# A change to a kernel

A Trainium2 kernel in raw Bass. Each change is traced through the code before it is run; then its result is given, and at the end why.

## The inputs

From the reference program:

~~~python
kernel_name = 'mk_cond_resid_d2_seqx_r2_f8fc12'
~~~

The reference program's inputs, by name, type and shape:

~~~text
x: float32 [4, 1024, 512]
cond_2048: float32 [4, 1024]
L0_cond_W_in: float32 [2048, 512]
L0_cond_W_conv: float32 [1024, 1, 4]
L0_cond_b_conv: float32 [1024]
L0_cond_ln_g: float32 [1024]
L0_cond_ln_b: float32 [1024]
L0_cond_W_xproj: float32 [48, 1024]
L0_cond_W_dt: float32 [16, 16]
L0_cond_b_dt: float32 [16]
L0_cond_A_log: float32 [16]
L0_cond_D: float32 [1024]
L0_cond_W_out: float32 [512, 1024]
L1_cond_q_weight: float32 [512, 512]
L1_cond_k_weight: float32 [512, 512]
L1_cond_v_weight: float32 [512, 512]
L1_cond_w_weight: float32 [512, 512]
L1_cond_u_weight: float32 [512, 512]
~~~

## The kernel

This version passes the check below. Parts that the changes do not touch are left out, as marked.

~~~python
from contextlib import ExitStack
import numpy as np
import concourse.bass as bass
from concourse import mybir
f32 = mybir.dt.float32
f32r = mybir.dt.float32r
bf16 = mybir.dt.bfloat16
ALU = mybir.AluOpType
ACT = mybir.ActivationFunctionType
P = 128
BATCH, SEQ, MODEL, INNER, STATES, TAPS = 4, 1024, 512, 1024, 16, 4
HEADS = 16
HD = MODEL // HEADS
NM, NQ, NK, NH = INNER // P, SEQ // P, MODEL // P, SEQ // 512
HALF = INNER // 2
START = 2
def start_counts(engine, semaphores):
    for s in semaphores:
        engine.sem_inc(s, START)
def pre_phase(nc, I, Xp, Xn, Bp, Ad, Cm):
    with ExitStack() as ctx:
        sb = lambda n, s, d=f32: ctx.enter_context(nc.sbuf_tensor("a_" + n, s, d))
# ... lines 23 to 29 stand in the diff
        ln_g = sb("ln_g", [P, INNER]); ln_b = sb("ln_b", [P, INNER])
        w_xp = sb("w_xp", [P, NM, 3 * STATES]); w_dt = sb("w_dt", [STATES, 64])
        b_dt = sb("b_dt", [STATES, 1]); a_log = sb("a_log", [STATES, 1]); neg_a = sb("neg_a", [STATES, 1])
        ident = sb("ident", [P, P]); idle = sb("idle", [P, 1])
        padded = sb("padded", [P, 2, TAPS - 1 + SEQ]); acc = sb("acc", [P, 2, SEQ]); xc_t = sb("xc_t", [P, NM, SEQ])
        stats = sb("stats", [P, 2, 6]); mv = sb("mv", [P, 2]); var_eps = sb("var_eps", [P, 1]); std = sb("std", [P, 1])
        rstd = sb("rstd", [P, 2]); nmr = sb("nmr", [P, 2])
        xn0 = sb("xn0", [P, 2, INNER]); xg = sb("xg", [P, 2, INNER]); xn = sb("xn", [P, 4, INNER])
        x1 = sb("x1", [P, 4, INNER], bf16); r1 = sb("r1", [P, 2, INNER]); x2 = sb("x2", [P, 2, INNER], bf16); x3 = sb("x3", [P, 2, INNER], bf16)
        square = sb("square", [P, INNER]); sumsq = sb("sumsq", [P, NQ])
        xn_t = sb("xn_t", [P, 2, NM, P]); xproj = sb("xproj", [P, NQ, 3 * STATES])
        ssm = sb("ssm", [P, NQ]); root = sb("root", [P, NQ]); geq = sb("geq", [P, NQ]); nrm = sb("nrm", [P, NQ])
        bd = sb("bd", [P, NQ, STATES]); b1 = sb("b1", [P, NQ, STATES], bf16); br1 = sb("br1", [P, NQ, STATES]); b2 = sb("b2", [P, NQ, STATES], bf16); b3 = sb("b3", [P, NQ, STATES], bf16)
        c_t = sb("c_t", [STATES, SEQ]); dt_t = sb("dt_t", [STATES, SEQ]); th = sb("th", [STATES, SEQ]); ad = sb("ad", [STATES, SEQ])
        pa = [pb(f"pa{i}", [P, 1024]) for i in range(2)]
        pt = pb("pt", [P, 1024]); px = pb("px", [P, 512])
        consts = sem("consts"); const_c = sem("const_c"); x_in = sem("x_in"); s_xr = sem("s_xr"); s_ev = sem("s_ev"); s_tap = sem("s_tap"); s_conv = sem("s_conv"); s_xc = sem("s_xc")
        s_tp = sem("s_tp"); s_dv = sem("s_dv"); s_sd = sem("s_sd"); s_nmr = sem("s_nmr"); s_xn0 = sem("s_xn0"); s_xg = sem("s_xg"); s_xn = sem("s_xn")
        s_x1 = sem("s_x1"); s_ss = sem("s_ss"); s_r1 = sem("s_r1"); s_x2 = sem("s_x2"); s_x3 = sem("s_x3"); s_tb = sem("s_tb"); s_xnt = sem("s_xnt"); s_xp = sem("s_xp"); s_xe = sem("s_xe")
        o_x1 = [sem(f"o_x1{i}") for i in range(4)]; o_xn = [sem(f"o_xn{i}") for i in range(4)]
        o_x2 = [sem(f"o_x2{i}") for i in range(2)]; o_x3 = [sem(f"o_x3{i}") for i in range(2)]
        s_t3 = sem("s_t3"); s_c3 = sem("s_c3"); s_mm3 = sem("s_mm3"); s_th = sem("s_th"); s_ad = sem("s_ad"); s_rt = sem("s_rt"); s_v3 = sem("s_v3"); s_b1 = sem("s_b1"); o_3 = sem("o_3")
        with nc.Block() as block:
            @block.sync
            def _(sp):
                start_counts(sp, sems)
                for dst, src in ((w_in[:], I["w_in_t"][:, 0:INNER].rearrange("(k p) n -> p k n", p=P)),
                                 (w_conv[:], I["w_conv"].rearrange("(m p) o j -> p m (o j)", p=P)),
                                 (b_conv[:], I["b_conv"].rearrange("(m p) -> p m", p=P)),
                                 (ln_g[:], I["ln_g"].rearrange("(o n) -> o n", o=1).to_broadcast([P, INNER])),
                                 (ln_b[:], I["ln_b"].rearrange("(o n) -> o n", o=1).to_broadcast([P, INNER])),
                                 (w_xp[:], I["w_xproj_t"].rearrange("(m p) n -> p m n", p=P)),
                                 (w_dt[:], I["w_dt_t"]), (b_dt[:], I["b_dt"].rearrange("(p o) -> p o", o=1)), (a_log[:], I["a_log"].rearrange("(p o) -> p o", o=1)),
                                 (ident[:], I["ident"])):
                    sp.dma_start(dst, src, allow_slow_non_contiguous=True).then_inc(consts, 16)
                sp.wait_ge(consts, START + 160)
# ... lines 66 to 71 left out
            def _(act):
                act.wait_ge(consts, START + 160)
                nc.scalar.activation(neg_a[:], a_log[:], ACT.Tanh).then_inc(s_th, 1)
        with nc.Block() as block:
            @block.sync
            def _(sp):
                with sp.Fori(0, BATCH) as b:
                    sp.wait_ge(s_xr, START + b * NM)
                    sp.wait_ge(s_ev, START + b * NM)
                    sp.dma_start(x_t[:], I["x_t"][bass.ds(b, 1)].rearrange("o (k p) t -> p (o k) t", p=P)).then_inc(x_in, 16)
                    sp.dma_start(temb[:], I["t_emb"][bass.ds(b, 1)].rearrange("o (m p) -> p (o m)", p=P), allow_slow_non_contiguous=True).then_inc(x_in, 16)
                    xp_b = Xp.rearrange("(i h b) (t c) -> b i t h c", i=3, h=2, c=HALF)[bass.ds(b, 1)].rearrange("o i t h c -> i (o t) h c")
                    def parts(s):
                        q = s - 1
                        if 0 <= q < NQ:
                            sp.wait_ge(s_xn, START + b * NQ + q + 1)
                            sp.wait_ge(s_x1, START + b * NQ + q + 1)
                            sp.dma_start(Xn[bass.ds(b, 1)].rearrange("o t c -> (o t) c")[q * P:(q + 1) * P, :], xn[:, q % 4, :]).then_inc(o_xn[q % 4], 16)
# ... lines 90 to 98 left out
                    bp = Bp[:, bass.ds(b, 1)].rearrange("i o (q p) d -> i p (o q) d", p=P)
# ... lines 100 to 112 left out
            def _(pe):
                with pe.Fori(0, BATCH) as b:
                    pe.wait_ge(x_in, START + b * 32 + 32)
                    for m in range(NM):
# ... lines 117 to 121 left out
                        for h in range(NH):
                            for k in range(NK):
                                mm = nc.tensor.matmul(pa[m % 2][:, h * 512:h * 512 + 512], w_in[:, k, m * P:(m + 1) * P], x_t[:, k, h * 512:h * 512 + 512], start=(k == 0), stop=(k == NK - 1))
                        mm.then_inc(s_xr, 1)
                    pe.wait_ge(s_xc, START + b * NM + NM)
                    for s in range(NQ + 3):
                        if s < NQ:
                            if s >= 2:
                                pe.wait_ge(s_xn0, START + b * NQ + s - 1)
                            for m in range(NM):
                                mm = nc.tensor.transpose(pa[s % 2][:, m * P:(m + 1) * P], xc_t[:, m, s * P:(s + 1) * P], ident[:])
                            mm.then_inc(s_tp, 1)
                        q = s - 2
                        if 0 <= q < NQ:
# ... lines 136 to 138 left out
                            for m in range(NM):
                                mm = nc.tensor.transpose(pt[:, m * P:(m + 1) * P], xn[:, q % 4, m * P:(m + 1) * P], ident[:])
                            mm.then_inc(s_tb, 1)
                        q = s - 3
                        if 0 <= q < NQ:
# ... lines 144 to 146 left out
                            for m in range(NM):
                                mm = nc.tensor.matmul(px[:, 0:3 * STATES], xn_t[:, q % 2, m, :], w_xp[:, m, :], start=(m == 0), stop=(m == NM - 1))
                            mm.then_inc(s_xp, 1)
                    pe.wait_ge(s_xe, START + b * NQ + NQ)
                    for j in range(2):
                        for q in range(NQ):
                            mm = nc.tensor.transpose(pa[j][0:STATES, q * P:(q + 1) * P], xproj[:, q, (j + 1) * STATES:(j + 2) * STATES], ident[:])
                        mm.then_inc(s_t3, 1)
                    pe.wait_ge(s_c3, START + b * 2 + 2)
                    for h in range(NH):
                        mm = nc.tensor.matmul(pt[0:64, h * 512:h * 512 + 512], w_dt[:], dt_t[:, h * 512:h * 512 + 512], start=True, stop=True)
# ... lines 158 to 226 left out
            def _(dve):
                with dve.Fori(0, BATCH) as b:
                    for m in range(NM):
                        dve.wait_ge(s_tap, START + b * NM + m + 1)
                        for j in range(TAPS - 1):
                            if j:
                                dve.wait_ge(s_conv, START + b * (3 * NM) + 3 * m + j)
                            nc.vector.scalar_tensor_tensor(out=acc[:, m % 2, :], in0=padded[:, m % 2, j:j + SEQ], scalar=w_conv[:, m, j:j + 1], in1=acc[:, m % 2, :],
                                                           op0=ALU.mult, op1=ALU.add).then_inc(s_conv, 1)
                    for s in range(NQ + 3):
                        if s < NQ:
                            dve.wait_ge(s_tp, START + b * NQ + s + 1)
# ... lines 239 to 264 left out
                        if 0 <= q < NQ:
                            dve.wait_ge(s_x1, START + b * NQ + q + 1)
# ... lines 267 to 270 left out
                            nc.vector.tensor_copy(out=xn_t[:, q % 2], in_=pt[:].rearrange("p (m t) -> p m t", m=NM)).then_inc(s_xnt, 1)
# ... lines 272 to 283 left out
                    nc.vector.tensor_tensor(out=bd[:], in0=xproj[:, :, 0:STATES], in1=nrm[:].rearrange("p (q o) -> p q o", o=1).to_broadcast([P, NQ, STATES]), op=ALU.mult).then_inc(s_v3, 1)
                    dve.wait_ge(s_v3, START + b * 5 + 5)
                    nc.vector.tensor_copy(out=b1[:], in_=bd[:]).then_inc(s_b1, 1)
                    dve.wait_ge(s_b1, START + b * 3 + 1)
                    nc.vector.tensor_tensor(out=br1[:], in0=bd[:], in1=b1[:], op=ALU.subtract).then_inc(const_c, 1)
                    dve.wait_ge(const_c, START + b + 2)
                    nc.vector.tensor_copy(out=b2[:], in_=br1[:]).then_inc(s_b1, 1)
                    dve.wait_ge(s_b1, START + b * 3 + 2)
# ... lines 292 to 304 stand in the diff
        pb = lambda n, s, d: ctx.enter_context(nc.psum_tensor("b_" + n, s, d))
        sems = []
        def sem(n):
            sems.append(ctx.enter_context(nc.semaphore("b_" + n)))
            return sems[-1]
        bd_all = sb("bd_all", [K, SEQ * STATES], bf16)
        decay_all = sb("decay_all", [128, SEQ], f32)
        c_all = sb("c_all", [128, SEQ], f32)
        mask_b = sb("mask_b", [K, 128], f32)
        mask_c = sb("mask_c", [128, T, 32], f32)
        x_moving = sb("x_moving", [K, 2, T * HALF], bf16)
        b_weights = sb("b_weights", [K, 2, T, 128], bf16)
        c_weights = sb("c_weights", [128, 2, T, 32], f32)
        decay = sb("decay", [128, 2, T], f32)
        z = sb("z", [128, HALF], f32)
# ... lines 320 to 327 stand in the diff
        bx_ready = sem("bx_ready")
        z_ready = sem("z_ready")
        h_ready = sem("h_ready")
        read = sem("read")
        y_free = sem("y_free")
        y_out = [sem(f"y_out{i}") for i in range(2)]
        with nc.Block() as block:
# ... lines 335 to 342 stand in the diff
                row = 0
                for part, copies in ((0, 3), (1, 2), (2, 1)):
# ... lines 345 to 351 stand in the diff
                nc.vector.memset(h[:, RING - 1, :], 0.0).then_inc(zeros_ready, 1)
                nc.vector.memset(c_weights[:, 1, T - 1, :], 0.0).then_inc(zeros_ready, 1)
            @block.tensor
            def _(pe):
                pe.wait_ge(zeros_ready, START + 3)
                nc.tensor.matmul(y_psum[0][:], zeros[:, 0:128], zeros[:], start=True, stop=True).then_inc(read, AHEAD)
                nc.tensor.matmul(y_psum[1][:], zeros[:, 0:128], zeros[:], start=True, stop=True).then_inc(y_free, 1)
        with nc.Block() as block:
            @block.sync
            def _(sp):
                with sp.Fori(0, LOOPS) as it:
                    for i in range(2):
                        sp.wait_ge(read, START + it * STEPS + (AHEAD - 15 if i == 0 else AHEAD + 1))
                        t0 = it * STEPS + i * T
# ... lines 366 to 371 stand in the diff
                    for i in range(2):
                        t0 = it * STEPS + i * T
                        pool.wait_ge(read, START + it * STEPS + (AHEAD - 15 if i == 0 else AHEAD + 1))
                        bd = bd_all[:, bass.ds(t0 * STATES, T * STATES)].rearrange("k (t o d) -> k t o d", o=1, d=STATES).to_broadcast([K, T, 8, STATES])
                        mb = mask_b[:].rearrange("k (o r d) -> k o r d", o=1, d=STATES).to_broadcast([K, T, 8, STATES])
                        nc.gpsimd.tensor_tensor(out=b_weights[:, i].rearrange("k t (r d) -> k t r d", d=STATES), in0=bd, in1=mb, op=ALU.mult).then_inc(w_ready[i], 1)
                        cc = c_all[:, bass.ds(t0, T)].rearrange("p (t o) -> p t o", o=1).to_broadcast([128, T, 32])
                        nc.gpsimd.tensor_tensor(out=c_weights[:, i], in0=cc, in1=mask_c[:], op=ALU.mult).then_inc(w_ready[i], 1)
                        nc.gpsimd.tensor_copy(out=decay[:, i], in_=decay_all[:, bass.ds(t0, T)]).then_inc(w_ready[i], 1)
            @block.tensor
            def _(pe):
                def readout(it, u):
                    i, tt = (u // T) % 2, u % T
                    pe.wait_ge(h_ready, START + it * (2 * STEPS) + 2 * (u + 1))
                    if u % 4 == 0:
                        pe.wait_ge(y_free, START + it * (STEPS // 4) + u // 4)
# ... lines 388 to 391 left out
                with pe.Fori(0, LOOPS) as it:
                    for u in range(STEPS):
                        i, tt = u // T, u % T
                        if tt == 0:
                            pe.wait_ge(x_in[i], START + it * 48 + 48)
                            pe.wait_ge(w_ready[i], START + it * 3 + 3)
                        if u == 0 or u == 1:
                            pe.wait_ge(h_ready, START + it * (2 * STEPS) + 2 * max(u - 1, 0))
                        else:
# ... lines 401 to 406 stand in the diff
                for j in range(4):
                    m = nc.tensor.matmul(y_psum[1][32 * j:32 * j + 32, 0:128], c_weights[:, 1, T - 1, :],
                                         h[:, RING - 1, 128 * j:128 * j + 128], start=False, stop=True, skip_group_check=True)
                m.then_inc(read, 1)
            @block.vector
            def _(dve):
                HW = HALF // 2
                with dve.Fori(0, LOOPS) as it:
                    for u in range(STEPS):
# ... lines 416 to 418 left out
                        dve.wait_ge(bx_ready, START + it * STEPS + (u + 1))
                        for g in range(2):
                            c = slice(g * HW, (g + 1) * HW)
                            dve.wait_ge(h_ready, START + it * (2 * STEPS) + (2 * u - 1 + g if 2 * u - 1 + g > 0 else g * 0))
                            nc.vector.scalar_tensor_tensor(out=z[:, c], in0=h[:, (u - 1) % RING, c], scalar=decay[:, i, tt:tt + 1], in1=bx[u % 2][:, c],
                                                           op0=ALU.mult, op1=ALU.add).then_inc(z_ready, 1)
                        dve.wait_ge(read, START + it * STEPS + (AHEAD + u - 2))
                        for g in range(2):
                            c = slice(g * HW, (g + 1) * HW)
                            dve.wait_ge(z_ready, START + it * (2 * STEPS) + (2 * u + 1 + g))
# ... lines 429 to 431 left out
            def _(act):
                with act.Fori(0, LOOPS) as it:
                    for q in range(STEPS // 4):
                        i = (4 * q) // T
                        act.wait_ge(read, START + it * STEPS + (AHEAD + 4 * q + 5))
                        if (4 * q) % T == 0:
                            act.wait_ge(y_out[i], START + it * 64)
                        nc.scalar.copy(y_stage[:, i, q % (T // 4), :], y_psum[q % 2][:, 0:128]).then_inc(y_free, 1)
                        if (4 * q + 4) % T == 0:
                            act.wait_ge(y_free, START + it * (STEPS // 4) + (q + 2))
# ... lines 442 to 450 stand in the diff
        sems = []
# ... lines 452 to 480 stand in the diff
                            sp.wait_ge(s_t2, START + b * NQ + max(q - 1, 0))
                            if q >= 4:
# ... lines 483 to 488 stand in the diff
                            sp.wait_ge(s_x1, START + b * NQ + q + 1)
                            sp.dma_start(X1[bass.ds(b, 1)].rearrange("o t c -> (o t) c")[q * P:(q + 1) * P, :], x1[:, q % 2, :]).then_inc(o_x1[q % 2], 16)
                for i in range(2):
                    sp.wait_ge(o_x1[i], START + 64 * BATCH)
# ... lines 493 to 513 stand in the diff
                            pe.wait_ge(s_cp, START + b * NQ + q + 1)
                            pe.wait_ge(s_x1, START + b * NQ + max(q - 1, 0))
                            for m in range(NM):
                                mm = nc.tensor.matmul(po[q % 2][:], yg_t[:, q % 2, m, :], w_out[:, m, :], start=(m == 0), stop=(m == NM - 1))
                            mm.then_inc(s_o, 1)
            @block.scalar
# ... lines 520 to 535 stand in the diff
                    for q in range(NQ):
                        pool.wait_ge(y_in[q % 2], START + b * (16 * NQ) + 32 * (q // 2 + 1))
                        nc.gpsimd.tensor_tensor(out=xn[:, q % 2, :], in0=xn[:, q % 2, :], in1=d_row[:], op=ALU.mult).then_inc(s_dx, 1)
            @block.vector
            def _(dve):
                with dve.Fori(0, BATCH) as b:
                    for s in range(NQ + 2):
                        q = s
                        if q < NQ:
                            dve.wait_ge(s_dx, START + b * NQ + q + 1)
# ... lines 546 to 552 stand in the diff
                        if q >= 0:
                            dve.wait_ge(s_o, START + b * NQ + q + 1)
                            dve.wait_ge(x_in[q % 4], START + b * 32 + 16 * (q // 4 + 1))
                            dve.wait_ge(o_x1[q % 2], START + b * 64 + 16 * (q // 2))
                            nc.vector.tensor_tensor(out=x1[:, q % 2, :], in0=x[:, q % 4, :], in1=po[q % 2][:], op=ALU.add).then_inc(s_x1, 1)
def proj_phase(nc, I, X1, QK, V, X2, WDC):
    NP = 2 * NK
    STEPS = NQ + NP
    with ExitStack() as ctx:
        sb = lambda n, s, d=f32: ctx.enter_context(nc.sbuf_tensor("d_" + n, s, d))
        pb = lambda n, s, d=f32: ctx.enter_context(nc.psum_tensor("d_" + n, s, d))
        sems = []
        def sem(n):
            sems.append(ctx.enter_context(nc.semaphore("d_" + n)))
            return sems[-1]
        mats = "qkvwu"
        w = {j: sb("w_" + j, [P, NK, MODEL]) for j in mats}
        ident = sb("ident", [P, P])
        v_rows = sb("v_rows", [P, BATCH, MODEL]); u_row = sb("u_row", [P, MODEL]); s1_row = sb("s1_row", [P, MODEL])
        qk = sb("qk", [P, 2 * NK * BATCH]); qk_col = sb("qk_col", [P, NK * BATCH]); idle = sb("idle", [P, 1])
        pt = pb("pt", [P, MODEL]); pv = pb("pv", [P, MODEL]); pvt = pb("pvt", [P, MODEL]); psk = pb("psk", [P, MODEL])
        pqk = [pb(f"pqk{i}", [P, SEQ]) for i in range(2)]
        consts = sem("consts"); styles = sem("styles"); act_setup = sem("act_setup"); sums = sem("sums"); dve_setup = sem("dve_setup"); rows_in = sem("rows_in"); row_in = sem("row_in")
        x_in = [sem(f"x_in{i}") for i in range(NQ)]
        s_xs = sem("s_xs"); s_st = sem("s_st"); s_mv = sem("s_mv"); s_ve = sem("s_ve"); s_sd = sem("s_sd"); s_nm = sem("s_nm"); s_xl = sem("s_xl")
        s_tp = sem("s_tp"); s_xt = sem("s_xt"); s_pv = sem("s_pv"); s_v = sem("s_v"); s_vt = sem("s_vt"); s_vc = sem("s_vc"); s_sk = sem("s_sk"); s_x2 = sem("s_x2"); s_wu = sem("s_wu")
        s_qk = sem("s_qk"); s_qf = sem("s_qf"); s_hi = sem("s_hi"); s_lo = sem("s_lo")
        o_v = [sem(f"o_v{i}") for i in range(2)]; o_x2 = [sem(f"o_x2{i}") for i in range(2)]; o_qk = [sem(f"o_qk{i}") for i in range(2)]
        def load_rows(sp, n):
            sp.dma_start(s1_row[:], I["t_emb"][bass.ds(n, 1), 0:MODEL].to_broadcast([P, MODEL])).then_inc(row_in, 16)
            sp.dma_start(u_row[:], WDC[2, bass.ds(n, 1), :].to_broadcast([P, MODEL])).then_inc(row_in, 16)
        with ExitStack() as setup:
            tb = lambda n, s: setup.enter_context(nc.sbuf_tensor("d_" + n, s, f32))
            w2 = [tb(f"w2_{j}", [P, NK, MODEL]) for j in mats]
            s_col = tb("s_col", [P, 2 * NK, BATCH]); ssq = tb("ssq", [P, 2 * NK, BATCH])
            rows = tb("rows", [BATCH, 3, MODEL]); s2_rows = tb("s2_rows", [BATCH, MODEL])
            with nc.Block() as block:
                @block.sync
                def _(sp):
                    start_counts(sp, sems)
                    for b in range(BATCH):
                        sp.dma_start(s_col[:, :, b], I["t_emb"][b].rearrange("(m p) -> p m", p=P), allow_slow_non_contiguous=True).then_inc(styles, 16)
                    sp.dma_start(s2_rows[:], I["t_emb"][:, MODEL:2 * MODEL]).then_inc(styles, 16)
                    sp.dma_start(ident[:], I["ident"]).then_inc(styles, 16)
                    for n, j in enumerate(mats):
                        if n:
                            sp.wait_ge(consts, START + 16 * n)
                        sp.dma_start(w[j][:], I[j + "_t"].rearrange("(k p) n -> p k n", p=P)).then_inc(consts, 16)
# ... lines 601 to 603 left out
                    for b in range(BATCH):
                        sp.dma_start(v_rows[:, b, :], WDC[0, b:b + 1, :].to_broadcast([P, MODEL])).then_inc(rows_in, 16)
# ... lines 606 to 608 left out
                def _(act):
                    act.wait_ge(styles, START + 16 * (BATCH + 2))
                    nc.scalar.activation(ssq[:], s_col[:], ACT.Square).then_inc(act_setup, 1)
                    for n, j in enumerate(mats):
                        act.wait_ge(consts, START + 16 * (n + 1))
# ... lines 614 to 618 left out
                def _(pe):
                    for n, j in enumerate(mats):
                        pe.wait_ge(act_setup, START + n + 2)
                        if n < 2:
                            for ot in range(NK):
                                for k in range(NK):
                                    c = (n * NK + ot) * BATCH
                                    mm = nc.tensor.matmul(pt[:, c:c + BATCH], w2[n][:, k, ot * P:(ot + 1) * P], ssq[:, k, :], start=(k == 0), stop=(k == NK - 1))
                        else:
                            for k in range(NK):
                                mm = nc.tensor.matmul((pv, pvt, psk)[n - 2][0:BATCH, :], ssq[:, (0 if n == 2 else NK) + k, :], w2[n][:, k, :], start=(k == 0), stop=(k == NK - 1))
# ... lines 630 to 707 left out
        with nc.Block() as block:
            @block.sync
            def _(sp):
                def body(b, ahead):
# ... lines 712 to 714 left out
                    for s in range(STEPS + 1):
# ... lines 716 to 726 left out
                        if e >= 0:
                            ot, j = e // 2, e % 2
                            for part, t, s_t in ((0, hi, s_hi), (1, lo, s_lo)):
                                sp.wait_ge(s_t, START + b * NP + e + 1)
                                dst = QK[2 * j + part].rearrange("b (t p) s -> b t p s", p=P)[bass.ds(b, 1)].rearrange("o t p s -> (o t) p s")[ot]
# ... lines 732 to 744 left out
            def _(pe):
                def body(b, ahead):
                    for s in range(STEPS):
                        q = s
                        if q < NQ:
                            pe.wait_ge(s_xl, START + b * NQ + q + 1)
                            pe.wait_ge(s_xt, START + b * NQ + q)
                            for k in range(NK):
                                mm = nc.tensor.transpose(pt[:, k * P:(k + 1) * P], xl[:, q, k * P:(k + 1) * P], ident[:])
                            mm.then_inc(s_tp, 1)
                        q = s - 1
                        if 0 <= q < NQ:
                            pe.wait_ge(s_xt, START + b * NQ + q + 1)
                            pe.wait_ge(s_v, START + b * NQ + q)
                            for k in range(NK):
                                mm = nc.tensor.matmul(pv[:], xl_t[:, k, q * P:(q + 1) * P], w["v"][:, k, :], start=(k == 0), stop=(k == NK - 1))
                            mm.then_inc(s_pv, 1)
                        q = s - 2
                        if 0 <= q < NQ:
                            pe.wait_ge(s_v, START + b * NQ + q + 1)
                            pe.wait_ge(s_vc, START + b * NQ + q)
                            for k in range(NK):
                                mm = nc.tensor.transpose(pvt[:, k * P:(k + 1) * P], v[:, q % 2, k * P:(k + 1) * P], ident[:])
                            mm.then_inc(s_vt, 1)
                        q = s - 3
                        if 0 <= q < NQ:
# ... lines 771 to 774 left out
                            for k in range(NK):
                                mm = nc.tensor.matmul(psk[:], v_t[:, k, :], wu_b[:, k, :], start=(k == 0), stop=(k == NK - 1))
                            mm.then_inc(s_sk, 1)
                        e = s - NQ
                        if e >= 0:
                            ot, j = e // 2, e % 2
                            pe.wait_ge(s_qf, START + b * NP + max(e - 1, 0))
                            for h in range(NH):
                                for k in range(NK):
                                    mm = nc.tensor.matmul(pqk[e % 2][:, h * 512:h * 512 + 512], w["qk"[j]][:, k, ot * P:(ot + 1) * P], xl_t[:, k, h * 512:h * 512 + 512], start=(k == 0), stop=(k == NK - 1))
# ... lines 785 to 845 left out
def attention_phase(nc, I, QK, V, OT):
    GROUP = P // HD
    NGROUPS = BATCH * HEADS // GROUP
# ... lines 849 to 852 left out
    STEPS = NH * NQ
    HALFQ = SEQ // NH
    PIECES = 4
    RING = 3
# ... lines 857 to 861 left out
    with ExitStack() as ctx:
        sb = lambda n, s, d=f32: ctx.enter_context(nc.sbuf_tensor("e_" + n, s, d))
        pb = lambda n, s, d=f32: ctx.enter_context(nc.psum_tensor("e_" + n, s, d))
        sems = []
        def sem(n):
            sems.append(ctx.enter_context(nc.semaphore("e_" + n)))
            return sems[-1]
# ... lines 869 to 871 left out
        ident = sb("ident", [P, P]); ones = sb("ones", [P, HD])
# ... lines 873 to 878 left out
        consts = sem("consts"); cleared = sem("cleared")
# ... lines 880 to 884 left out
        o_out = [ctx.enter_context(nc.semaphore(f"e_o_out{i}")) for i in range(NH)]
        LOADS = 7 * 16
        def load(sp, n, i):
            for stack, order in ((qs[i], (0, 0, 1)), (ks[i], (2, 3, 2))):
                for row, part in enumerate(order):
                    src = QK[part].rearrange("b (g h p) s -> (b g) p h s", h=GROUP, p=HD)[bass.ds(n, 1)].rearrange("o p h s -> (o p) h s")
# ... lines 891 to 895 left out
        def max_unit(pe, n, i, turn, u):
            row, half = divmod(u, NH)
# ... lines 898 to 907 left out
        def scores_pair(pe, n, i, s, pair):
            half, kt = divmod(s, NQ)
            pe.wait_ge(exps, START + n * (2 * STEPS) + (2 * s - 1 + pair))
            for j in range(2):
                h = 2 * pair + j
                mm = nc.tensor.matmul(p_exp[pair][:, j, :], ks[i][:, h, kt * P:(kt + 1) * P], qs[i][:, h, half * HALFQ:(half + 1) * HALFQ], start=True, stop=True)
# ... lines 914 to 922 left out
        def products_d(pe, n, i, s):
# ... lines 924 to 926 left out
            for h in range(GROUP):
                mm = nc.tensor.matmul(p_d[HD * h:HD * (h + 1), :], ones[:], probs[:, s % 2, h, :], start=(kt == 0), stop=(kt == NQ - 1), skip_group_check=True)
# ... lines 929 to 1041 left out
        LOOPS = (NGROUPS - 2) // RING
# ... lines 1043 to 1078 left out
def out_phase(nc, I, OT, X2, WDC, out):
    with ExitStack() as ctx:
        sb = lambda n, s, d=f32: ctx.enter_context(nc.sbuf_tensor("f_" + n, s, d))
        sems = []
        def sem(n):
            sems.append(ctx.enter_context(nc.semaphore("f_" + n)))
            return sems[-1]
        w = sb("w", [P, NK, MODEL]); wdc = [sb(f"wdc{i}", [P, MODEL]) for i in range(2)]; wb = [sb(f"wb{i}", [P, NK, MODEL]) for i in range(2)]
        ot = [sb(f"ot{i}", [P, NK, SEQ]) for i in range(2)]; x2 = sb("x2", [P, 4, MODEL]); o = sb("o", [P, 4, MODEL])
        po = [ctx.enter_context(nc.psum_tensor(f"f_po{i}", [P, MODEL], f32)) for i in range(4)]
        consts = sem("consts"); b_in = [sem(f"b_in{i}") for i in range(2)]; x_in = [sem(f"x_in{i}") for i in range(4)]; s_wb = sem("s_wb"); s_o = sem("s_o"); s_x = sem("s_x"); o_out = [sem(f"o_out{i}") for i in range(4)]
        with nc.Block() as block:
            @block.sync
            def _(sp):
                start_counts(sp, sems)
                sp.dma_start(w[:], I["w_t"].rearrange("(k p) n -> p k n", p=P)).then_inc(consts, 16)
                with sp.Fori(0, BATCH // 2) as it:
                    for i in range(2):
                        b = it * 2 + i
                        sp.wait_ge(s_o, START + it * (2 * NQ))
                        sp.dma_start(ot[i][:], OT.rearrange("(b g) p s -> b p g s", b=BATCH)[bass.ds(b, 1)].rearrange("o p g s -> (o p) g s")).then_inc(b_in[i], 16)
                        sp.dma_start(wdc[i][:], WDC[1, bass.ds(b, 1), :].to_broadcast([P, MODEL])).then_inc(b_in[i], 16)
                        for s in range(NQ + 3):
                            q = s
                            if q < NQ:
                                sp.wait_ge(s_x, START + it * (2 * NQ) + i * NQ + max(q - 3, 0))
                                sp.dma_start(x2[:, q % 4, :], X2[bass.ds(b, 1)].rearrange("o t c -> (o t) c")[q * P:(q + 1) * P, :]).then_inc(x_in[q % 4], 16)
                            q = s - 3
                            if q >= 0:
                                sp.wait_ge(s_x, START + it * (2 * NQ) + i * NQ + q + 1)
                                sp.dma_start(out[bass.ds(b, 1)].rearrange("o t c -> (o t) c")[q * P:(q + 1) * P, :], o[:, q % 4, :]).then_inc(o_out[q % 4], 16)
# ... lines 1110 to 1112 left out
            def _(pool):
                pool.wait_ge(consts, START + 16)
                with pool.Fori(0, BATCH // 2) as it:
                    for i in range(2):
                        pool.wait_ge(b_in[i], START + it * 32 + 32)
                        nc.gpsimd.tensor_tensor(out=wb[i][:], in0=w[:], in1=wdc[i][:].rearrange("p (o n) -> p o n", o=1).to_broadcast([P, NK, MODEL]), op=ALU.mult).then_inc(s_wb, 1)
            @block.tensor
            def _(pe):
                with pe.Fori(0, BATCH // 2) as it:
                    for i in range(2):
                        pe.wait_ge(s_wb, START + it * 2 + i + 1)
                        pe.wait_ge(b_in[i], START + it * 32 + 32)
                        for q in range(NQ):
                            pe.wait_ge(s_x, START + it * (2 * NQ) + (i * NQ + q - 3 if i * NQ + q > 3 else 0))
                            for k in range(NK):
                                mm = nc.tensor.matmul(po[q % 4][:], ot[i][:, k, q * P:(q + 1) * P], wb[i][:, k, :], start=(k == 0), stop=(k == NK - 1))
                            mm.then_inc(s_o, 1)
            @block.vector
            def _(dve):
                with dve.Fori(0, BATCH // 2) as it:
                    for i in range(2):
                        for q in range(NQ):
                            dve.wait_ge(s_o, START + it * (2 * NQ) + i * NQ + q + 1)
                            dve.wait_ge(x_in[q % 4], START + it * 64 + i * 32 + 16 * (q // 4 + 1))
                            dve.wait_ge(o_out[q % 4], START + it * 64 + i * 32 + 16 * (q // 4))
                            nc.vector.tensor_tensor(out=o[:, q % 4, :], in0=x2[:, q % 4, :], in1=po[q % 4][:], op=ALU.add).then_inc(s_x, 1)
def build(nc, I, out):
    def scratch(name, shape, dtype=f32):
        return nc.dram_tensor(name, shape, dtype, kind="Internal").ap()
    Xp = scratch("xn_parts", [3 * 2 * BATCH, SEQ * HALF], bf16)
    Xn = scratch("xn_full", [BATCH, SEQ, INNER])
    Bp = scratch("b_parts", [3, BATCH, SEQ, STATES], bf16)
# ... lines 1145 to 1150 stand in the diff
    X2 = scratch("x2_full", [BATCH, SEQ, MODEL])
# ... lines 1152 to 1159 stand in the diff
def kernel(**inputs):
    import concourse.bacc as bacc
    from concourse.bass_utils import run_bass_kernel_spmd
    turned = lambda name: np.ascontiguousarray(np.asarray(inputs[name]).T)
    plain = lambda name: np.ascontiguousarray(inputs[name])
    mask_b = np.zeros((6 * 2 * BATCH, P), np.float32)
    for k in range(mask_b.shape[0]):
        r = k % (2 * BATCH)
        mask_b[k, r * STATES:(r + 1) * STATES] = 1
    mask_c = np.zeros((P, 16, 32), np.float32)
    for p in range(P):
# ... lines 1171 to 1177 stand in the diff
        "b_dt": plain("L0_cond_b_dt"), "a_log": plain("L0_cond_A_log"), "D": plain("L0_cond_D"), "w_out_t": turned("L0_cond_W_out"),
        "ident": np.eye(P, dtype=np.float32), "mask_b": mask_b, "mask_c": mask_c,
    }
    for j in "qkvwu":
        arrays[j + "_t"] = turned(f"L1_cond_{j}_weight")
    nc = bacc.Bacc("TRN2", target_bir_lowering=False, num_devices=1)
    I = {n: nc.dram_tensor(f"in_{n}_dram", a.shape, mybir.dt.from_np(a.dtype), kind="ExternalInput").ap() for n, a in arrays.items()}
    out = nc.dram_tensor("out_dram", (BATCH, SEQ, MODEL), f32, kind="ExternalOutput").ap()
    build(nc, I, out)
    r = run_bass_kernel_spmd(nc, [{f"in_{n}_dram": a for n, a in arrays.items()}], core_ids=[0])
    return r.results[0]["out_dram"]
~~~

## The check

Each version is built for the chip and then run in the instruction-level simulator with its race detector on. The run must end, and the outputs must be finite and agree with the reference within bounds. A version can fail by a data race, a semaphore race, a deadlock, NaN or inf, wrong values, a read of memory that it has not written, or a refusal by the build. The simulator fills memory that was never written with NaN and refuses most reads of bytes that still belong to an earlier tile.

## Change 1, to the kernel above

~~~diff
--- before.py
+++ after.py
@@ -23,7 +23,7 @@
         pb = lambda n, s, d=f32: ctx.enter_context(nc.psum_tensor("a_" + n, s, d))
         sems = []
         def sem(n):
-            sems.append(ctx.enter_context(nc.semaphore("a_" + n)))
+            sems.append(nc.alloc_semaphore(name="a_" + n))
             return sems[-1]
         w_in = sb("w_in", [P, NK, INNER]); x_t = sb("x_t", [P, NK, SEQ])
         temb = sb("temb", [P, NM]); w_conv = sb("w_conv", [P, NM, TAPS]); b_conv = sb("b_conv", [P, NM])
@@ -292,13 +292,19 @@
                     nc.vector.tensor_tensor(out=b3[:], in0=br1[:], in1=b2[:], op=ALU.subtract).then_inc(s_b1, 1)
                     dve.wait_ge(s_th, START + b * 2 + 3)
                     nc.vector.tensor_scalar(out=ad[:], in0=th[:], scalar1=neg_a[:], scalar2=1.0, op0=ALU.mult, op1=ALU.add).then_inc(s_ad, 1)
-def scan_phase(nc, Xp, Bp, Ad, Cm, Y, maskB_d, maskC_d):
+        nc.clear_and_free_semaphores(sems)
+def scan_phase(nc, I, Xp, Bp, Ad, Cm, Y, SG):
     T = 16
     STEPS = 2 * T
     LOOPS = SEQ // STEPS
     ROWS = 2 * BATCH
     K = 6 * ROWS
     RING = 4
+    GC = 256
+    PIECES = [(h, n, k) for h in range(2) for n in range(HALF // GC) for k in range(NK)]
+    PIECE_AT = {4 + c * (STEPS - 4) // len(PIECES): piece for c, piece in enumerate(PIECES)}
+    GATE_AFTER = {STEPS // 8 + 1: 0, STEPS // 4 - 1: 1}
+    assert LOOPS == BATCH * NQ and len(PIECE_AT) == len(PIECES)
     AHEAD = STEPS
     with ExitStack() as ctx:
         sb = lambda n, s, d: ctx.enter_context(nc.sbuf_tensor("b_" + n, s, d))
@@ -320,8 +326,11 @@
         h = sb("h", [128, RING, HALF], f32)
         y_stage = sb("y_stage", [128, 2, T // 4, 128], f32)
         zeros = sb("zeros", [K, HALF], bf16)
+        w_gate = sb("w_gate", [128, NK, INNER], f32); x_tile = sb("x_tile", [128, NK, 128], f32); sg = sb("sg", [128, 2, HALF], f32)
+        gate = [pb(f"gate{i}", [128, HALF], f32) for i in range(2)]
         bx = [pb(f"bx{i}", [128, HALF], f32) for i in range(2)]
         y_psum = [pb(f"y_psum{i}", [128, 512], f32) for i in range(2)]
+        tile_in = sem("tile_in"); gate_ready = sem("gate_ready"); gate_taken = sem("gate_taken"); sg_out = [sem(f"sg_out{i}") for i in range(2)]
         consts_in = sem("consts_in"); zeros_ready = sem("zeros_ready")
         x_in = [sem(f"x_in{i}") for i in range(2)]
         w_ready = [sem(f"w_ready{i}") for i in range(2)]
@@ -335,8 +344,8 @@
             @block.sync
             def _(sp):
                 start_counts(sp, sems)
-                sp.dma_start(mask_b[:], maskB_d).then_inc(consts_in, 16)
-                sp.dma_start(mask_c[:], maskC_d).then_inc(consts_in, 16)
+                sp.dma_start(mask_b[:], I["mask_b"]).then_inc(consts_in, 16)
+                sp.dma_start(mask_c[:], I["mask_c"]).then_inc(consts_in, 16)
                 for half in range(2):
                     sp.dma_start(c_all[64 * half:64 * half + 64, :], Cm).then_inc(consts_in, 16)
                     sp.dma_start(decay_all[64 * half:64 * half + 64, :], Ad).then_inc(consts_in, 16)
@@ -345,7 +354,8 @@
                     for _ in range(2 * copies):
                         sp.dma_start(bd_all[row:row + BATCH, :], Bp[part].rearrange("b t d -> b (t d)")).then_inc(consts_in, 16)
                         row += BATCH
-                sp.wait_ge(consts_in, START + 18 * 16)
+                sp.dma_start(w_gate[:], I["w_in_t"][:, INNER:2 * INNER].rearrange("(k p) n -> p k n", p=128)).then_inc(consts_in, 16)
+                sp.wait_ge(consts_in, START + 19 * 16)
             @block.vector
             def _(dve):
                 nc.vector.memset(zeros[:], 0.0).then_inc(zeros_ready, 1)
@@ -366,6 +376,9 @@
                         for row, parts in ((0, 3), (24, 2), (40, 1)):
                             src = Xp[0:parts * ROWS, bass.ds(t0 * HALF, T * HALF)]
                             sp.dma_start(x_moving[row:row + parts * ROWS, i, :], src).then_inc(x_in[i], 16)
+                        if i == 0:
+                            sp.wait_ge(gate_ready, START + it * 2)
+                            sp.dma_start(x_tile[:], I["x_tiles"][bass.ds(it, 1)].rearrange("o p k t -> (o p) k t")).then_inc(tile_in, 16)
             @block.gpsimd
             def _(pool):
                 with pool.Fori(0, LOOPS) as it:
@@ -401,6 +414,15 @@
                             pe.wait_ge(z_ready, START + it * (2 * STEPS) + 2 * (u - 1))
                         nc.tensor.matmul(bx[u % 2][:], b_weights[:, i, tt, :], x_moving[:, i, tt * HALF:(tt + 1) * HALF],
                                          start=True, stop=True).then_inc(bx_ready, 1)
+                        if u in PIECE_AT:
+                            half, n, k = PIECE_AT[u]
+                            if (half, n, k) == PIECES[0]:
+                                pe.wait_ge(tile_in, START + it * 16 + 16)
+                                pe.wait_ge(gate_taken, START + it * 2)
+                            c = half * HALF + n * GC
+                            mm = nc.tensor.matmul(gate[half][:, n * GC:(n + 1) * GC], x_tile[:, k, :], w_gate[:, k, c:c + GC], start=(k == 0), stop=(k == NK - 1))
+                            if n == HALF // GC - 1 and k == NK - 1:
+                                mm.then_inc(gate_ready, 1)
                         readout(it, u - 1)
                 pe.wait_ge(h_ready, START + LOOPS * 2 * STEPS)
                 u = STEPS - 1
@@ -442,9 +464,17 @@
                             dst = Y[bass.ds(it * STEPS + i * T, T)].rearrange("(q s) r (j c) -> j (s r) q c", s=4, j=4)
                             for j in range(4):
                                 act.dma_start(dst[j], y_stage[32 * j:32 * j + 32, i]).then_inc(y_out[i], 16)
+                        if q in GATE_AFTER:
+                            half = GATE_AFTER[q]
+                            act.wait_ge(gate_ready, START + it * 2 + half + 1)
+                            act.wait_ge(sg_out[half], START + it * 16)
+                            nc.scalar.activation(sg[:, half, :], gate[half][:], ACT.Silu).then_inc(gate_taken, 1)
+                            act.wait_ge(gate_taken, START + it * 2 + half + 1)
+                            act.dma_start(SG[bass.ds(it, 1)].rearrange("o p c -> (o p) c")[:, half * HALF:(half + 1) * HALF], sg[:, half, :]).then_inc(sg_out[half], 16)
                 for i in range(2):
                     act.wait_ge(y_out[i], START + LOOPS * 64)
-def gate_phase(nc, I, Xn, Y, X1):
+                    act.wait_ge(sg_out[i], START + LOOPS * 16)
+def gate_phase(nc, I, Xn, Y, SG, X1):
     with ExitStack() as ctx:
         sb = lambda n, s, d=f32: ctx.enter_context(nc.sbuf_tensor("c_" + n, s, d))
         pb = lambda n, s, d=f32: ctx.enter_context(nc.psum_tensor("c_" + n, s, d))
@@ -452,29 +482,25 @@
         def sem(n):
             sems.append(ctx.enter_context(nc.semaphore("c_" + n)))
             return sems[-1]
-        w_gate = sb("w_gate", [P, NK, INNER]); w_out = sb("w_out", [P, NM, MODEL]); ident = sb("ident", [P, P]); d_row = sb("d_row", [P, INNER])
-        x_t = sb("x_t", [P, NK, SEQ])
+        w_out = sb("w_out", [P, NM, MODEL]); ident = sb("ident", [P, P]); d_row = sb("d_row", [P, INNER])
         y = sb("y", [P, 2, INNER]); xn = sb("xn", [P, 2, INNER]); x = sb("x", [P, 4, MODEL])
         sg = sb("sg", [P, 2, INNER]); t2 = sb("t2", [P, INNER]); yg = sb("yg", [P, 2, INNER]); yg_t = sb("yg_t", [P, 2, NM, P]); x1 = sb("x1", [P, 2, MODEL])
-        pg = [pb(f"pg{i}", [P, INNER]) for i in range(2)]; pt = pb("pt", [P, INNER]); po = [pb(f"po{i}", [P, MODEL]) for i in range(2)]
-        consts = sem("consts"); xt_in = sem("xt_in")
+        pt = [pb(f"pt{i}", [P, INNER]) for i in range(2)]; po = [pb(f"po{i}", [P, MODEL]) for i in range(2)]
+        consts = sem("consts"); g_in = [sem(f"g_in{i}") for i in range(2)]
         y_in = [sem(f"y_in{i}") for i in range(2)]; x_in = [sem(f"x_in{i}") for i in range(4)]; o_x1 = [sem(f"o_x1{i}") for i in range(2)]
-        s_g = sem("s_g"); s_sg = sem("s_sg"); s_dx = sem("s_dx"); s_t2 = sem("s_t2"); s_yg = sem("s_yg"); s_tp = sem("s_tp"); s_cp = sem("s_cp"); s_o = sem("s_o"); s_x1 = sem("s_x1")
+        s_dx = sem("s_dx"); s_t2 = sem("s_t2"); s_yg = sem("s_yg"); s_tp = sem("s_tp"); s_cp = sem("s_cp"); s_o = sem("s_o"); s_x1 = sem("s_x1")
         with nc.Block() as block:
             @block.sync
             def _(sp):
                 start_counts(sp, sems)
-                for dst, src in ((w_gate[:], I["w_in_t"][:, INNER:2 * INNER].rearrange("(k p) n -> p k n", p=P)),
-                                 (w_out[:], I["w_out_t"].rearrange("(m p) n -> p m n", p=P)),
+                for dst, src in ((w_out[:], I["w_out_t"].rearrange("(m p) n -> p m n", p=P)),
                                  (d_row[:], I["D"].rearrange("(o n) -> o n", o=1).to_broadcast([P, INNER])), (ident[:], I["ident"])):
                     sp.dma_start(dst, src).then_inc(consts, 16)
-                sp.wait_ge(consts, START + 64)
+                sp.wait_ge(consts, START + 48)
         with nc.Block() as block:
             @block.sync
             def _(sp):
                 with sp.Fori(0, BATCH) as b:
-                    sp.wait_ge(s_g, START + b * NQ)
-                    sp.dma_start(x_t[:], I["x_t"][bass.ds(b, 1)].rearrange("o (k p) t -> p (o k) t", p=P)).then_inc(xt_in, 16)
                     for s in range(NQ + 3):
                         q = s
                         if q < NQ:
@@ -483,6 +509,8 @@
                                 sp.wait_ge(s_x1, START + b * NQ + q - 3)
                             sp.dma_start(y[:, q % 2, :], Y[q * P:(q + 1) * P].rearrange("t (h b) c -> b t h c", h=2)[bass.ds(b, 1)].rearrange("o t h c -> (o t) h c")).then_inc(y_in[q % 2], 16)
                             sp.dma_start(xn[:, q % 2, :], Xn[bass.ds(b, 1)].rearrange("o t c -> (o t) c")[q * P:(q + 1) * P, :]).then_inc(y_in[q % 2], 16)
+                            sp.wait_ge(s_yg, START + b * NQ + max(q - 1, 0))
+                            sp.dma_start(sg[:, q % 2, :], SG.rearrange("(b q) p c -> b q p c", q=NQ)[bass.ds(b, 1)].rearrange("o q p c -> (o q) p c")[q]).then_inc(g_in[q % 2], 16)
                             sp.dma_start(x[:, q % 4, :], I["x"][bass.ds(b, 1)].rearrange("o t c -> (o t) c")[q * P:(q + 1) * P, :]).then_inc(x_in[q % 4], 16)
                         q = s - 3
                         if q >= 0:
@@ -493,21 +521,13 @@
             @block.tensor
             def _(pe):
                 with pe.Fori(0, BATCH) as b:
-                    pe.wait_ge(xt_in, START + b * 16 + 16)
                     for s in range(NQ + 2):
-                        q = s
-                        if q < NQ:
-                            pe.wait_ge(s_sg, START + b * NQ + max(q - 1, 0))
-                            for h in range(2):
-                                for k in range(NK):
-                                    mm = nc.tensor.matmul(pg[q % 2][:, h * 512:h * 512 + 512], x_t[:, k, q * P:(q + 1) * P], w_gate[:, k, h * 512:h * 512 + 512], start=(k == 0), stop=(k == NK - 1))
-                            mm.then_inc(s_g, 1)
                         q = s - 1
                         if 0 <= q < NQ:
                             pe.wait_ge(s_yg, START + b * NQ + q + 1)
-                            pe.wait_ge(s_cp, START + b * NQ + q)
+                            pe.wait_ge(s_cp, START + b * NQ + max(q - 1, 0))
                             for m in range(NM):
-                                mm = nc.tensor.transpose(pt[:, m * P:(m + 1) * P], yg[:, q % 2, m * P:(m + 1) * P], ident[:])
+                                mm = nc.tensor.transpose(pt[q % 2][:, m * P:(m + 1) * P], yg[:, q % 2, m * P:(m + 1) * P], ident[:])
                             mm.then_inc(s_tp, 1)
                         q = s - 2
                         if 0 <= q < NQ:
@@ -520,16 +540,11 @@
             def _(act):
                 with act.Fori(0, BATCH) as b:
                     for s in range(NQ + 1):
-                        q = s
-                        if q < NQ:
-                            act.wait_ge(s_g, START + b * NQ + q + 1)
-                            act.wait_ge(s_yg, START + b * NQ + max(q - 1, 0))
-                            nc.scalar.activation(sg[:, q % 2, :], pg[q % 2][:], ACT.Silu).then_inc(s_sg, 1)
                         q = s - 1
                         if q >= 0:
                             act.wait_ge(s_tp, START + b * NQ + q + 1)
                             act.wait_ge(s_o, START + b * NQ + max(q - 1, 0))
-                            nc.scalar.copy(yg_t[:, q % 2], pt[:].rearrange("p (m t) -> p m t", m=NM)).then_inc(s_cp, 1)
+                            nc.scalar.copy(yg_t[:, q % 2], pt[q % 2][:].rearrange("p (m t) -> p m t", m=NM)).then_inc(s_cp, 1)
             @block.gpsimd
             def _(pool):
                 with pool.Fori(0, BATCH) as b:
@@ -546,7 +561,7 @@
                             dve.wait_ge(s_yg, START + b * NQ + q)
                             nc.vector.tensor_tensor(out=t2[:], in0=xn[:, q % 2, :], in1=y[:, q % 2, :], op=ALU.add).then_inc(s_t2, 1)
                             dve.wait_ge(s_t2, START + b * NQ + q + 1)
-                            dve.wait_ge(s_sg, START + b * NQ + q + 1)
+                            dve.wait_ge(g_in[q % 2], START + b * 64 + 16 * (q // 2 + 1))
                             dve.wait_ge(s_tp, START + b * NQ + max(q - 1, 0))
                             nc.vector.tensor_tensor(out=yg[:, q % 2, :], in0=t2[:], in1=sg[:, q % 2, :], op=ALU.mult).then_inc(s_yg, 1)
                         q = s - 2
@@ -1145,6 +1160,7 @@
     Ad = scratch("decays", [BATCH * STATES, SEQ])
     Cm = scratch("c_rows", [BATCH * STATES, SEQ])
     Y = scratch("scan_out", [SEQ, 2 * BATCH, HALF])
+    SG = scratch("silu_gate", [BATCH * NQ, P, INNER])
     X1 = scratch("x1_full", [BATCH, SEQ, MODEL])
     QK = scratch("qk_parts", [4, BATCH, MODEL, SEQ])
     V = scratch("v_groups", [BATCH * HEADS * HD // P, SEQ, P])
@@ -1152,8 +1168,8 @@
     WDC = scratch("coefs", [3, BATCH, MODEL])
     OT = scratch("attended", [BATCH * HEADS * HD // P, P, SEQ])
     pre_phase(nc, I, Xp, Xn, Bp, Ad, Cm)
-    scan_phase(nc, Xp, Bp, Ad, Cm, Y, I["mask_b"], I["mask_c"])
-    gate_phase(nc, I, Xn, Y, X1)
+    scan_phase(nc, I, Xp, Bp, Ad, Cm, Y, SG)
+    gate_phase(nc, I, Xn, Y, SG, X1)
     proj_phase(nc, I, X1, QK, V, X2, WDC)
     attention_phase(nc, I, QK, V, OT)
     out_phase(nc, I, OT, X2, WDC, out)
@@ -1171,7 +1187,8 @@
         for t in range(16):
             mask_c[p, t, (t % 4) * 8 + p // STATES] = 1
     arrays = {
-        "x": plain("x"), "x_t": np.ascontiguousarray(np.asarray(inputs["x"]).transpose(0, 2, 1)), "t_emb": plain("cond_2048"),
+        "x": plain("x"), "x_t": np.ascontiguousarray(np.asarray(inputs["x"]).transpose(0, 2, 1)), "x_tiles": np.ascontiguousarray(np.asarray(inputs["x"]).reshape(BATCH * NQ, P, NK, P).transpose(0, 3, 2, 1)),
+        "t_emb": plain("cond_2048"),
         "w_in_t": turned("L0_cond_W_in"), "w_conv": plain("L0_cond_W_conv"), "b_conv": plain("L0_cond_b_conv"),
         "ln_g": plain("L0_cond_ln_g"), "ln_b": plain("L0_cond_ln_b"), "w_xproj_t": turned("L0_cond_W_xproj"),
         "w_dt_t": np.ascontiguousarray(np.pad(turned("L0_cond_W_dt"), ((0, 0), (0, 64 - STATES)))),
~~~

### Trace

1. Hunks in order.
 - `pre_phase`: semaphores come from `nc.alloc_semaphore(name="a_" + n)` instead of a context, and `nc.clear_and_free_semaphores(sems)` ends the phase.
 - `scan_phase`: gains `I` and `SG`, `PIECES`, `PIECE_AT`, `GATE_AFTER`; SBUF `w_gate`, `x_tile`, `sg`; two PSUM tensors `gate`; semaphores `tile_in`, `gate_ready`, `gate_taken`, `sg_out`.
 - Scan setup: one more DMA on `consts_in`, count 19.
 - Scan SP: an `x_tile` load. Scan PE: gate matmuls. Scan ACT: Silu and a store to `SG`.
 - `gate_phase`: the gate matmul, Silu and `x_t` go; `sg` is loaded under `g_in`; `pt` becomes two tensors.
 - Host: `SG` scratch and the array `x_tiles`.

2. Constants. NK = 4, so `PIECES` has 2·2·4 = 16 entries. `4 + c * 28 // 16` gives 4, 5, 7, 9, 11, 12, 14, 16, 18, 19, 21, 23, 25, 26, 28, 30, all distinct. LOOPS = 32 = BATCH·NQ. The assertion holds. `GATE_AFTER` is {5: 0, 7: 1}.

3. Setup count. Masks 2, `c_all`/`decay_all` 4, `bd_all` 6+4+2 = 12, `w_gate` 1: total 19, matching `START + 19 * 16`. New semaphores enter `sems`, so `start_counts` covers them.

4. Space. Scan PSUM: `gate` 2, `bx` 2, `y_psum` 2 banks, six of eight. SBUF grows by 16 + 2 + 4 KiB on roughly 100 KiB. Gate phase PSUM: `pt` 2×2 banks, `po` 2×1, again six. All fits.

5. Does the gate layout compute x·W? `x_tiles` is `reshape(32, 128, 4, 128).transpose(0, 3, 2, 1)`, so element [bq, p, k, t] is x at time t, feature k·128+p. `w_gate` uses "(k p) n". The product of `x_tile[:, k, :]` and `w_gate[:, k, c:c + GC]` is [time, 256 columns], accumulated over k. Layout agrees.

6. Can the two column groups in one bank destroy each other? The Trainium skill's PSUM page states that a first matmul clears bits over the bank, not data. Group n=0 ends with k=3 before n=1, k=0 starts, so only completed sums lose their bits. Interleaved `bx` and readout matmuls use other banks. Values stand.

7. `x_tile` reuse. SP waits `gate_ready >= START + it * 2` before reloading; the second increment of an iteration is at u=30 on the last piece, and matmuls complete in program order. PE waits `tile_in >= START + it * 16 + 16` at u=4. For it=0 the wait is START. One DMA is in flight, so partial counts cannot mix.

8. Does that SP wait stall the scan? For it=1, i=0, `read` must reach START+49, about u=16 of it=0; x_moving for i=0 is issued; then SP waits for u=30. PE for u=16..31 uses slot 1, already issued in it=0. The i=1 load follows. No cycle.

9. ACT against PE. For it=0, q=5 needs `read` START+57 (u=24), and `gate_ready` START+1 comes at u=16. q=7 needs START+65, met by the readout at u=0 of it=1, and `gate_ready` START+2 from u=30. PE then waits at u=4 of it=1 for `gate_taken` START+2. ACT needs nothing from PE past u=0, so it proceeds. At it=31 the tail readout after the loop supplies the last `read`. Progress is assured.

10. `sg` in the scan. The activation waits `sg_out[half] >= START + it * 16`, the store waits ACT's own `gate_taken`, and the end waits both at `START + LOOPS * 16`. `gate[0]` is read while PE fills `gate[1]`: different banks. PE rewrites `gate[0]` only after both takes.

11. Gate phase `sg` slots. SP loads slot q%2 after `s_yg >= b*8 + max(q-1, 0)`, so the reader of q-2 is done. DVE waits `g_in[q % 2] >= b*64 + 16*(q//2+1)`: q=0 gives 16, q=7 gives 64. Four loads per slot per batch agree with 64. q=0 of b=1 waits for all 8 multiplies of b=0. The wait cannot hang, because multiply q-2 needs only loads already issued.

12. `pt` double-buffering. Transpose q writes `pt[q % 2]` after `s_cp >= b*8 + max(q-1, 0)`, so copy q-2 has read it. The copy of q waits `s_tp` q+1. For q=0 of the next batch all copies are done. `yg` reuse keeps `s_tp >= max(q-1, 0)`. The removed blocks took `s_g`, `s_sg` and `xt_in`, and none of their printed waits remains. `SG` view "(b q) p c" selects b·8+q, the scan's `it`.

13. Lifetime of the `a_` semaphores. `nc.clear_and_free_semaphores(sems)` stands after the phase's Block, outside any Block, and emits clears on some engine. The next code is `scan_phase`, which allocates names through `nc.semaphore` and begins `start_counts(sp, sems)`: SP executes `sem_inc(s, START)`; DVE at once increments `zeros_ready`.

14. Question: if freed numbers are handed out again, what orders a clear with these increments? The engines run their own streams and, by the architecture page, synchronize only through semaphores. After the clear there is no printed barrier, and the scan's first Block has SP incrementing without a wait. A clear landing after SP's `sem_inc` would erase START; a clear not ordered with the increment or with `pe.wait_ge(zeros_ready, START + 3)` is a semaphore race. Whether the call carries its own barrier, and whether its numbers are reused at once, is not printed, and the Trainium skill does not say. About 45 names are freed and 18 requested next.

15. Could the old form have the same exposure? The context exit came after the Block too, but it shows no explicit clear in the text. The new call names a clear explicitly and only here, so earlier behaviour does not close the question.

16. Weighing. The moved gate path closes on counts, banks and order; its riskiest access, the `gate` overwrite at u=4, is closed by `pe.wait_ge(gate_taken, START + it * 2)`. The one place no printed line closes is the clear between `pre_phase` and `scan_phase`, unordered with SP's and DVE's first increments on possibly reused semaphores. A semaphore race is the likeliest failure, with a pass still possible if the call orders itself or its numbers are not reused.

Verdict before the run: it fails with a semaphore race (chance of passing: 46 in 100).

### Result

The version failed with a semaphore race.

~~~text
SemaphoreRace: SP (I-1609) increments semaphore 100:b_tile_in from 0 to 2 but is not ordered after Pool (I-1605), which cleared it: on hardware the increment may land before that and be discarded.
~~~

## Trying a fix

Step 14 found it: Pool I-1605 is a clear from `nc.clear_and_free_semaphores(sems)`, SP I-1609 the START increment (0 to 2) of reused semaphore 100, `b_tile_in`. The release must be ordered before `start_counts`; the `nc.semaphore` context, kept by later phases, did this in the passing version.

~~~diff
--- before.py
+++ after.py
@@ -24,5 +24,5 @@
         sems = []
         def sem(n):
-            sems.append(nc.alloc_semaphore(name="a_" + n))
+            sems.append(ctx.enter_context(nc.semaphore("a_" + n)))
             return sems[-1]
         w_in = sb("w_in", [P, NK, INNER]); x_t = sb("x_t", [P, NK, SEQ])
@@ -293,5 +293,4 @@
                     dve.wait_ge(s_th, START + b * 2 + 3)
                     nc.vector.tensor_scalar(out=ad[:], in0=th[:], scalar1=neg_a[:], scalar2=1.0, op0=ALU.mult, op1=ALU.add).then_inc(s_ad, 1)
-        nc.clear_and_free_semaphores(sems)
 def scan_phase(nc, I, Xp, Bp, Ad, Cm, Y, SG):
     T = 16
~~~

The unordered Pool clear disappears, and the `a_` semaphores return to the release form under which the kernel passed. The gate matmuls, Silu, `SG` store and reload stay. The new risks are the semaphores added for `tile_in`, `gate_ready`, `gate_taken`, `sg_out` and `g_in`, if released numbers are not shared, and a fault in the moved gate path that the early stop hid. The recounted waits and bank totals close there, so a pass is likely. Chance of passing: 88 in 100.

The patched version stopped with an error in the simulator.

~~~text
RuntimeError: Attempt to update semaphore #144 f_o_out0 but uncleared and last updated by a_o_3
~~~

### A second try, on top of the first

The first fault is gone, but the patch fell short: it shows that the context form neither clears nor resets a released number. Number 144, last incremented as `a_o_3`, is handed out again as `f_o_out0`, and `start_counts` increments it uncleared. `f_s_x`, incremented just before, raised nothing, so only the four `f_o_out` names at the end of the list appear to lack fresh numbers. Change 1 adds five semaphores in the scan (`tile_in`, `gate_ready`, `gate_taken`, two `sg_out`) and in the gate phase two `g_in` for the removed `xt_in`, `s_g`, `s_sg`: net four. Four must be saved. `consts_in` rests at START+304 and `zeros_ready` at START+3 after setup, so they can carry the tile loads and the takes. The `sg` load can count on `y_in`, which Pool awaits before the `s_dx` that DVE awaits. No clear is then needed.

~~~diff
--- before.py
+++ after.py
@@ -330,5 +330,5 @@
         bx = [pb(f"bx{i}", [128, HALF], f32) for i in range(2)]
         y_psum = [pb(f"y_psum{i}", [128, 512], f32) for i in range(2)]
-        tile_in = sem("tile_in"); gate_ready = sem("gate_ready"); gate_taken = sem("gate_taken"); sg_out = [sem(f"sg_out{i}") for i in range(2)]
+        gate_ready = sem("gate_ready"); sg_out = [sem(f"sg_out{i}") for i in range(2)]
         consts_in = sem("consts_in"); zeros_ready = sem("zeros_ready")
         x_in = [sem(f"x_in{i}") for i in range(2)]
@@ -378,5 +378,5 @@
                         if i == 0:
                             sp.wait_ge(gate_ready, START + it * 2)
-                            sp.dma_start(x_tile[:], I["x_tiles"][bass.ds(it, 1)].rearrange("o p k t -> (o p) k t")).then_inc(tile_in, 16)
+                            sp.dma_start(x_tile[:], I["x_tiles"][bass.ds(it, 1)].rearrange("o p k t -> (o p) k t")).then_inc(consts_in, 16)
             @block.gpsimd
             def _(pool):
@@ -417,6 +417,6 @@
                             half, n, k = PIECE_AT[u]
                             if (half, n, k) == PIECES[0]:
-                                pe.wait_ge(tile_in, START + it * 16 + 16)
-                                pe.wait_ge(gate_taken, START + it * 2)
+                                pe.wait_ge(consts_in, START + it * 16 + 20 * 16)
+                                pe.wait_ge(zeros_ready, START + it * 2 + 3)
                             c = half * HALF + n * GC
                             mm = nc.tensor.matmul(gate[half][:, n * GC:(n + 1) * GC], x_tile[:, k, :], w_gate[:, k, c:c + GC], start=(k == 0), stop=(k == NK - 1))
@@ -468,6 +468,6 @@
                             act.wait_ge(gate_ready, START + it * 2 + half + 1)
                             act.wait_ge(sg_out[half], START + it * 16)
-                            nc.scalar.activation(sg[:, half, :], gate[half][:], ACT.Silu).then_inc(gate_taken, 1)
-                            act.wait_ge(gate_taken, START + it * 2 + half + 1)
+                            nc.scalar.activation(sg[:, half, :], gate[half][:], ACT.Silu).then_inc(zeros_ready, 1)
+                            act.wait_ge(zeros_ready, START + it * 2 + half + 4)
                             act.dma_start(SG[bass.ds(it, 1)].rearrange("o p c -> (o p) c")[:, half * HALF:(half + 1) * HALF], sg[:, half, :]).then_inc(sg_out[half], 16)
                 for i in range(2):
@@ -486,5 +486,5 @@
         sg = sb("sg", [P, 2, INNER]); t2 = sb("t2", [P, INNER]); yg = sb("yg", [P, 2, INNER]); yg_t = sb("yg_t", [P, 2, NM, P]); x1 = sb("x1", [P, 2, MODEL])
         pt = [pb(f"pt{i}", [P, INNER]) for i in range(2)]; po = [pb(f"po{i}", [P, MODEL]) for i in range(2)]
-        consts = sem("consts"); g_in = [sem(f"g_in{i}") for i in range(2)]
+        consts = sem("consts")
         y_in = [sem(f"y_in{i}") for i in range(2)]; x_in = [sem(f"x_in{i}") for i in range(4)]; o_x1 = [sem(f"o_x1{i}") for i in range(2)]
         s_dx = sem("s_dx"); s_t2 = sem("s_t2"); s_yg = sem("s_yg"); s_tp = sem("s_tp"); s_cp = sem("s_cp"); s_o = sem("s_o"); s_x1 = sem("s_x1")
@@ -510,5 +510,5 @@
                             sp.dma_start(xn[:, q % 2, :], Xn[bass.ds(b, 1)].rearrange("o t c -> (o t) c")[q * P:(q + 1) * P, :]).then_inc(y_in[q % 2], 16)
                             sp.wait_ge(s_yg, START + b * NQ + max(q - 1, 0))
-                            sp.dma_start(sg[:, q % 2, :], SG.rearrange("(b q) p c -> b q p c", q=NQ)[bass.ds(b, 1)].rearrange("o q p c -> (o q) p c")[q]).then_inc(g_in[q % 2], 16)
+                            sp.dma_start(sg[:, q % 2, :], SG.rearrange("(b q) p c -> b q p c", q=NQ)[bass.ds(b, 1)].rearrange("o q p c -> (o q) p c")[q]).then_inc(y_in[q % 2], 16)
                             sp.dma_start(x[:, q % 4, :], I["x"][bass.ds(b, 1)].rearrange("o t c -> (o t) c")[q * P:(q + 1) * P, :]).then_inc(x_in[q % 4], 16)
                         q = s - 3
@@ -549,5 +549,5 @@
                 with pool.Fori(0, BATCH) as b:
                     for q in range(NQ):
-                        pool.wait_ge(y_in[q % 2], START + b * (16 * NQ) + 32 * (q // 2 + 1))
+                        pool.wait_ge(y_in[q % 2], START + b * (24 * NQ) + 48 * (q // 2 + 1))
                         nc.gpsimd.tensor_tensor(out=xn[:, q % 2, :], in0=xn[:, q % 2, :], in1=d_row[:], op=ALU.mult).then_inc(s_dx, 1)
             @block.vector
@@ -561,5 +561,4 @@
                             nc.vector.tensor_tensor(out=t2[:], in0=xn[:, q % 2, :], in1=y[:, q % 2, :], op=ALU.add).then_inc(s_t2, 1)
                             dve.wait_ge(s_t2, START + b * NQ + q + 1)
-                            dve.wait_ge(g_in[q % 2], START + b * 64 + 16 * (q // 2 + 1))
                             dve.wait_ge(s_tp, START + b * NQ + max(q - 1, 0))
                             nc.vector.tensor_tensor(out=yg[:, q % 2, :], in0=t2[:], in1=sg[:, q % 2, :], op=ALU.mult).then_inc(s_yg, 1)
~~~

The patch drops exactly four names, so `f_o_out0` to `f_o_out3` should get fresh numbers. The first tile load brings `consts_in` to START+320, and four slot loads of 48 per batch make 192, which is 24 times NQ. The setup Block ends before either shared count moves again. Pool at q now also needs multiply q-2, whose loads are already issued, so no cycle forms. An exact fit without spare numbers, or a hidden fault in the gate path, is the remaining risk. Chance of passing: 88 in 100.

The patched version passed the check.

The run confirms the count: four names fewer end the reuse. It was not run on a chip. The patch cures the fault, since no clear and no reused number remain. The first try's "did this in the passing version" is false: the context form clears nothing. It gives up the batch clear, spare numbers and an independent `sg` load, as Pool's multiply now waits for it. No single hunk is proven, and no printed place needs the same mend.

## Why change 1 failed

Two rules decide the case. By the first message, an increment must be ordered after the clear of its semaphore, or it may be discarded. By the second, a number last raised under one name may not be raised under another before it is cleared. The architecture page of the Trainium skill gives the background: engines run their own streams and synchronize only through semaphores, 256 per NeuronCore.

Before the change neither rule was broken. The context form emitted no clear, and the kernel asked for four names fewer, so by this count each phase's names got numbers not raised before. The change added the names and the clear that lets numbers be reused. The clear alone lacked an order, and without it the names did not fit.

A chip would be exposed too: a lost START leaves `tile_in` two short, and `pe.wait_ge(tile_in, START + it * 16 + 16)` could then not be met even at `it` = 0. One load gives 16 of the 18 asked, and SP issues the next load only after `gate_ready`, which PE raises past that wait (not run).

The trace in hindsight. The forecast was right, and step 14 decided it. The first result settles its two open doubts: the call does not order itself against SP, and a freed number is reused at once. Both were left as guesses there. The run of the first try settles step 15: the context form issues no clear, so the old form did not have this exposure.

Step 14's "About 45 names are freed and 18 requested next" is right for the failing version. The printed `sem(` calls of `pre_phase` give 8 + 7 + 9 + 12 + 9 = 45. Those of `scan_phase` give `tile_in`, `gate_ready`, `gate_taken`, two `sg_out`, `consts_in`, `zeros_ready`, two `x_in`, two `w_ready`, `bx_ready`, `z_ready`, `h_ready`, `read`, `y_free` and two `y_out`: 18. The patched version requests 16 there.

What the trace did not do is compare the names that the change adds with the names it removes: seven against three, so four more. That difference explains why the clear mattered: simply taking it out left four names too many. The full total cannot be made from the printed code, because lines of `attention_phase` that may request semaphores are left out. That the earlier version just fitted is inferred from the message about `f_o_out0` and from the run that passed. The moved gate path, which steps 5 to 12 accepted, held in the patched version, though with some of its semaphores shared.

To carry over. When a change clears and frees semaphores between phases, check whether the next phase can be given the same numbers, and what orders its first increments on each engine after the clear. Before taking such a clear out, count the names of all the phases, since, as the second message puts it, a number left raised under one name may not be updated under another while it is uncleared.
